# A change to a kernel

A Trainium2 kernel in raw Bass. Each change is traced through the code before it is run; then its result is given, and at the end why.

## The inputs

From the reference program:

~~~python
kernel_name = 'mk_gnn_preln_d4_gnn_r8_69f7ee'
~~~

The reference program's inputs, by name, type and shape:

~~~text
x: float32 [12500, 64]
src: int32 [200000]
dst: int32 [200000]
edge_attr_16: float32 [200000, 16]
edge_type_8: int32 [200000]
edge_weight: float32 [200000]
edge_weight1: float32 [200000, 1]
node_type_4: int32 [12500]
L0_gnn_Wk: float32 [4, 64, 64]
L0_gnn_Wq: float32 [4, 64, 64]
L0_gnn_Wv: float32 [4, 64, 64]
L0_gnn_Wa: float32 [4, 64, 64]
L0_gnn_rel_att: float32 [4, 8, 16, 16]
L0_gnn_rel_msg: float32 [4, 8, 16, 16]
L0_gnn_rel_pri: float32 [4, 8]
L1_gnn_Wa: float32 [64, 64]
L1_gnn_att_w: float32 [128, 1]
L1_gnn_Wg: float32 [64, 64]
L1_gnn_gate_w: float32 [192, 1]
L2_gnn_coeff: float32 [64, 4]
L3_gnn_W1: float32 [144, 64]
L3_gnn_b1: float32 [64]
L3_gnn_W2: float32 [144, 64]
L3_gnn_b2: float32 [64]
L3_gnn_W3: float32 [144, 64]
L3_gnn_b3: float32 [64]
~~~

## The kernel

This version passes the check below. Parts that the changes do not touch are left out, as marked.

~~~python
from contextlib import ExitStack
import numpy as np
import concourse.bass as bass
from concourse import mybir
ALU = mybir.AluOpType
ACT = mybir.ActivationFunctionType
AX = mybir.AxisListType.X
F32 = mybir.dt.float32
BF16 = mybir.dt.bfloat16
F16 = mybir.dt.float16
I32 = mybir.dt.int32
U32 = mybir.dt.uint32
P = 128
N = 12500
E = 200000
D = 64
H = 4
# ... lines 18 to 21 left out
T = -(-N // P)
# ... lines 23 to 25 left out
CN = 46
J = -(-E // (P * CN)) * CN
NCN = J // CN
C = 23
NC = J // C
# ... lines 31 to 34 left out
C1 = C + 1
HF = D // 2
GRP = 14
assert T % GRP == 0
GROUPS = T // GRP
LNG = 8
LNGS = -(-T // LNG)
HOT = GROUPS * P // 2
# ... lines 43 to 45 left out
RING = 28
STEP = 4
SHARE = 5
assert STAT <= P and J % STEP == 0 and RING % STEP == 0
# ... lines 50 to 52 left out
ROUND = float(3 * 2 ** 22)
R0 = D + 2 * H
R1 = D + 3 + D
R3 = D + ED
G1 = 2 * D + 2
K17 = D + ED + 1
BATCH = 3
UNIT = 8
ARENA = 25600
# ... lines 62 to 67 stand in the diff
def wait(eng, sem, value):
    if isinstance(value, int) and value <= 0:
        return
    eng.wait_ge(sem, value)
    if not isinstance(value, int) and eng is CARRIER.get("sync"):
        eng.sem_inc(CARRIER["passed"], 1)
CARRIER = {}
# ... lines 75 to 81 left out
def sl(i, scale, offset, size):
    start = i * scale + offset
    return slice(start, start + size) if isinstance(start, int) else bass.ds(start, size)
class Gnn:
    pass
def bc(ap, shape):
    return ap.to_broadcast(shape)
def alloc(nc, ctx):
    g = Gnn()
    def sb(name, shape, dt=F32):
        return ctx.enter_context(nc.sbuf_tensor(name, shape, dt))
    def dram(name, shape, dt=F32):
        return nc.dram_tensor(name, shape, dt, kind="Internal").ap()
# ... lines 95 to 104 stand in the diff
    g.end_i = sb("end_i", [P, T], I32)
    g.deg = sb("deg", [P, T])
    g.onehot_type = sb("types", [P, T, NT])
    g.ident = sb("ident", [P, P])
    g.allT = sb("allT", [P, P])
    g.penT = sb("penT", [P, P])
    g.iota = sb("iota", [P, P])
    g.iota_b = sb("iota_b", [P, P], BF16)
    g.Wkv = sb("Wkv", [P, 2, P])
    g.Wq = sb("Wq", [P, 2, D])
    g.Wout = sb("Wout", [P, NT * D])
    g.Wrel = sb("Wrel", [P, ET, P])
    g.W1 = sb("W1", [P, 132])
    g.w2row = sb("w2row", [P, D])
    g.a2row = sb("a2row", [P, D])
    g.spread_poly = sb("spread_poly", [P, GRP * D])
    g.Wz = sb("Wz", [P, 3, D])
    g.Wt = sb("Wt", [P, 3, D])
    g.E17 = sb("E17", [P, T, ED + 1])
# ... lines 124 to 126 left out
    def new_pool_sem(name):
        made.append(ctx.enter_context(nc.semaphore(f"pool{len(made)}_{name}")))
# ... lines 129 to 138 left out
    g.tab3 = dram("tab3", [NP, D])
# ... lines 140 to 144 left out
def new_sem(nc, ctx, name):
    handle = ctx.enter_context(nc.semaphore(name))
# ... lines 147 to 158 left out
def view(g, at, *shape, dt=F32):
    n = int(np.prod(shape))
    if dt in (BF16, F16):
        ap = g.arena[:, at:at + -(-n // 2)].bitcast(dt)[:, 0:n]
        end = at + -(-n // 2)
    else:
        ap = g.arena[:, at:at + n]
        end = at + n
        if dt != F32:
            ap = ap.bitcast(dt)
    assert end <= ARENA, end
    if len(shape) == 2:
        ap = ap.rearrange("p (a b) -> p a b", b=shape[1])
# ... lines 172 to 177 stand in the diff
    return flat[first * J:last * J].rearrange("(p j) -> p j", j=J)
NORM_OPS = 8
def norm_buffers(g, at):
    xs, at = view(g, at, GRP, D)
    mean, at = view(g, at, GRP)
    var, at = view(g, at, GRP)
    return (xs, mean, var), at
def norm_cols(nc, dve, g, i, bufs, s_n, s_root):
    v = nc.vector
    xs, mean, var = bufs
    cols, full = sl(i, GRP, 0, GRP), [P, GRP, D]
# ... lines 189 to 191 left out
    v.tensor_reduce(mean, xs, AX, ALU.add).then_inc(s_n, 1)
    done(2)
    v.tensor_tensor(g.H[:, cols, :], g.X[:, cols, :], mean.unsqueeze(2).to_broadcast(full), ALU.subtract)\
# ... lines 195 to 198 left out
    v.tensor_reduce(var, xs, AX, ALU.add).then_inc(s_n, 1)
# ... lines 200 to 204 left out
    v.scalar_tensor_tensor(out=g.H[:, cols, :], in0=g.H[:, cols, :], scalar=0.0,
                           in1=var.unsqueeze(2).to_broadcast(full), op0=ALU.max, op1=ALU.mult).then_inc(s_n, 1)
# ... lines 207 to 209 left out
def first_phase(nc, ctx, g, a):
    sem = lambda n: new_sem(nc, ctx, "fp_" + n)
    s_pad, s_din, s_xin, s_ein, s_w, s_wlate, s_wconv, s_zero = map(sem, (
        "pad", "dst_in", "x_in", "edges_in", "weights_in", "late_weights_in", "conv_weights_in", "zeroed"))
    s_const, s_dst, s_prep, s_diff, s_oh, s_samp, s_less, s_taken, s_seg = map(sem, (
        "const", "dst_stored", "search_prepared", "differences", "row_steps", "row_samples", "less", "samples_taken", "segments"))
    s_att, s_attT, s_rel, s_wrel, s_late, s_lv, s_all = map(sem, (
        "att_turned", "att_copied", "att_multiplied", "relations", "late_products", "late_copied", "flags"))
    s_n, s_root, s_hm, s_tr, s_ht, s_kv, s_kvc, s_q, s_tab, s_tca, s_qdone = map(sem, (
        "norm", "root", "masked", "turned", "turned_copied", "kv", "kv_copied", "q_copied", "tab", "tab_copied", "q_stored"))
    s_start, s_look, s_d, s_one = map(sem, ("starts", "ends_stored", "d", "types"))
# ... lines 221 to 240 left out
    at = 0
    q, at = view(g, at, T, D)
    sq = q
    hm, at = view(g, at, GROUP, NT * D)
    ht, kv, tb = ([None] * 2 for _ in range(3))
    tb[0], at = view(g, at, 2, ET, 2 * D)
    ht[0], at = view(g, at, 4 * P)
    for b in range(2):
        kv[b], at = view(g, at, 2 * P)
    zeros, at = view(g, at, J)
    prev, at = view(g, at, 1, dt=I32)
    ty, at = view(g, at, T, dt=I32)
    tyf, at = view(g, at, T)
    ht[1], _ = view(g, at, 4 * P)
    att, at = view(g, at, ET, D)
    pri, at = view(g, at, ET)
    waT, at = view(g, at, 2 * D)
    vecs, at = view(g, at, 8)
    a2cols, at = view(g, at, P)
    steps_at = at
    steps, at = view(g, at, PART * PARTS, dt=BF16)
    attT, _ = view(g, at, ET, D)
    iota_i, at = view(g, at, PART, dt=I32)
    iota_h, at = view(g, at, PART, dt=F16)
# ... lines 265 to 267 left out
    begin_i, at = view(g, at, PARTS, dt=I32)
    begin, at = view(g, at, PARTS)
    heads, at = view(g, at, 1)
    limits, at = view(g, at, PARTS)
    bits, at = view(g, at, SEGS, dt=I32)
    samp, at = view(g, at, 2, S1, dt=BF16)
    delta, at = view(g, at, 2, S1, dt=BF16)
    dm, at = view(g, at, P)
    dm_b, at = view(g, at, P, dt=BF16)
    node_i, at = view(g, at, T1, dt=I32)
    node, at = view(g, at, T1)
    row, at = view(g, at, T1)
    inner_seg, at = view(g, at, T1)
    seg_i, at = view(g, at, T1, dt=I32)
    position, at = view(g, at, T1)
    part_i, at = view(g, at, 1, dt=I32)
    part, at = view(g, at, 1)
    look, at = view(g, at, 1, dt=I32)
    f, at = view(g, at, 8)
# ... lines 287 to 293 left out
    src, idx8 = g.src[:, :], g.spread[:, :].bitcast(I32)
# ... lines 295 to 299 left out
    with ExitStack() as inner:
        bank = lambda n: inner.enter_context(nc.psum_tensor("fp_" + n, [P, 512], F32))
        ps_t = bank("turn")
# ... lines 303 to 310 left out
        def _(sp):
# ... lines 312 to 334 left out
            for rows, width in ((g.rows0, R0), (g.rows1, R1), (g.rows3, R3), (g.rows3b, D)):
                sp.dma_start(rows[EP:EP + P, :], zeros[:, 0:width]).then_inc(s_zero, 16)
                sp.dma_start(rows[EP + P:EP + P + 1, :], zeros[0:1, 0:width]).then_inc(s_zero, 16)
            def blank(piece):
                sp.dma_start(blanks[:, piece, :], zeros.unsqueeze(1).to_broadcast([P, 2, J])).then_inc(s_zero, 16)
# ... lines 340 to 373 left out
        def _(pool):
            pool.memset(g.ident[:, :], 0.0).then_inc(s_const, 1)
            pool.iota(iota_i, pattern=[[1, PART]], base=0, channel_multiplier=0).then_inc(s_const, 1)
            pool.iota(begin_i, pattern=[[PART, PARTS]], base=0, channel_multiplier=0).then_inc(s_const, 1)
            pool.iota(node_i, pattern=[[1, T1]], base=0, channel_multiplier=T).then_inc(s_const, 1)
            pool.iota(part_i, pattern=[[0, 1]], base=0, channel_multiplier=1).then_inc(s_const, 1)
            pool.wait_ge(s_const, 5)
            pool.affine_select(out=g.ident[:, :], in_=g.ident[:, :], compare_op=ALU.not_equal, fill=1.0,
                               base=0, pattern=[[-1, P]], channel_multiplier=1).then_inc(s_const, 1)
            pool.wait_ge(s_const, 6)
            pool.affine_select(out=dm, in_=g.ident[:, :], compare_op=ALU.not_equal, fill=-1.0,
                               base=1, pattern=[[-1, P]], channel_multiplier=1).then_inc(s_const, 1)
# ... lines 386 to 404 left out
        def _(act):
# ... lines 406 to 435 left out
            def copy_turned(i, y):
                act.wait_ge(s_tr, i * PER + (y + 1))
                wait(act, s_kv, i * PER + (y - 1))
                nc.scalar.copy(ht[y % 2], ps_t[:, :]).then_inc(s_ht, 1)
            def copy_kv(i, y):
# ... lines 441 to 443 left out
                nc.scalar.copy(kv[b], ps_k[b][:, 0:2 * P]).then_inc(s_kvc, 1)
# ... lines 445 to 473 left out
        def _(pe):
# ... lines 475 to 479 left out
            for n, ts in enumerate(RUNS):
                wait(pe, s_less, n - 1)
                for slot, t in enumerate(ts):
                    rows = steps[:, t:t + (P - 1) * T + 1:T]
# ... lines 484 to 494 left out
            def turn(i, y):
                if y % PER == 0:
                    pe.wait_ge(s_hm, i + (1 + y // PER))
                wait(pe, s_ht, i * PER + y)
                for z in range(2):
                    for k in range(2):
                        to = (2 * z + k) * P
                        ins = nc.tensor.transpose(ps_t[:, to:to + P], hm[:, 2 * (y % PER) + z, 2 * k * D:2 * k * D + 2 * D],
                                                  g.ident[:, :])
                ins.then_inc(s_tr, 1)
            def project(i, y):
                b = y % 2
                pe.wait_ge(s_ht, i * PER + (y + 1))
# ... lines 508 to 551 left out
            nc.tensor.transpose(ps_w[0:D, P:P + D], g.W1[0:D, 0:D], g.ident[0:D, 0:D]).then_inc(s_late, 1)
# ... lines 553 to 557 left out
        def _(dve):
# ... lines 559 to 568 left out
            v.memset(g.pre[96:P, LAST:J], 0.0).then_inc(s_pad, 1)
# ... lines 570 to 598 left out
            def count_less(n):
                ts = RUNS[n]
                v.tensor_reduce(inner_seg[:, ts[0]:ts[-1] + 1], less[n % 2][:, 0:len(ts), :], AX, ALU.add).then_inc(s_taken, 1)
            for n, ts in enumerate(RUNS):
# ... lines 603 to 606 left out
                v.tensor_tensor(less[n % 2][:, 0:k, :], samples[n % 2][:, 0:k, 0:SEGS],
                                node[:, ts[0]:ts[-1] + 1].unsqueeze(2).to_broadcast([P, k, SEGS]), ALU.is_lt).then_inc(s_less, 1)
# ... lines 609 to 619 left out
            v.tensor_scalar(row, row, float(J), None, ALU.mult).then_inc(s_d, 1)
# ... lines 621 to 623 left out
            def norm_sum(n, ts):
                v.tensor_reduce(mean[:, ts], g.X[:, ts, :], AX, ALU.add).then_inc(s_n, 1)
# ... lines 626 to 632 left out
            def norm_var(n, ts):
# ... lines 634 to 636 left out
                v.tensor_reduce(var[:, ts], sq[:, ts, :], AX, ALU.add).then_inc(s_n, 1)
# ... lines 638 to 648 left out
            def body(i, n):
                wait(dve, s_tr, i * PER)
# ... lines 651 to 682 left out
            v.tensor_tensor(g.keep[:, 1:J], dst[:, 1:J], dst[:, 0:J - 1], ALU.is_equal).then_inc(s_all, 1)
# ... lines 684 to 686 left out
            v.tensor_reduce(f[:, 7:8], g.keep[:, :], AX, ALU.min).then_inc(s_all, 1)
# ... lines 688 to 693 left out
            v.tensor_tensor(window_l, window, node.unsqueeze(2).to_broadcast([P, T1, SEG]), ALU.is_lt).then_inc(s_d, 1)
            dve.wait_ge(s_d, 5)
            v.tensor_reduce(inner_seg, window_l, AX, ALU.add).then_inc(s_d, 1)
# ... lines 697 to 699 left out
            v.tensor_tensor(g.deg[:, :], position[:, 1:T1], position[:, 0:T], ALU.subtract).then_inc(s_d, 1)
            v.tensor_scalar(node, node, float(EP), None, ALU.add)
            v.tensor_scalar(ends, position[:, 1:T1], 1.0 + EP, None, ALU.subtract).then_inc(s_d, 1)
# ... lines 703 to 705 left out
            v.tensor_tensor(start, position[:, 0:T], node[:, 0:T], ALU.subtract).then_inc(s_d, 1)
# ... lines 707 to 711 left out
            v.tensor_scalar(g.end_i[:, :], ends, float(EP), None, ALU.add).then_inc(s_start, 1)
# ... lines 713 to 717 left out
            v.tensor_scalar(f[:, 1:2], part, float(J), float(J), ALU.mult, ALU.add)
# ... lines 719 to 721 left out
            v.tensor_tensor(f[:, 4:5], f[:, 0:1], f[:, 2:3], ALU.subtract).then_inc(s_d, 1)
            dve.wait_ge(s_d, 13)
            v.tensor_tensor(f[:, 5:6], f[:, 3:4], g.keep[:, 0:1], ALU.mult).then_inc(s_d, 1)
# ... lines 725 to 729 left out
            v.tensor_copy(g.allT[:, :], ps_w[:, 0:P]).then_inc(s_all, 1)
            v.tensor_copy(a2cols[0:D, :], vecs[0:D, 1:2].to_broadcast([D, P]))
            v.tensor_copy(waT[0:D, 0:D], ps_w[0:D, P:P + D])
            v.tensor_copy(waT[0:D, D:2 * D], ps_w[0:D, P:P + D]).then_inc(s_lv, 1)
            dve.wait_ge(s_all, 5)
            v.tensor_scalar(g.penT[:, :], g.allT[:, :], 1.0, BIG, ALU.subtract, ALU.mult)
            dve.wait_ge(s_late, 2)
# ... lines 737 to 747 stand in the diff
                .then_inc(s_gath[b], 16)
def store_rows(eng, i, b, rows, width, out, s_rows, s_stored):
    wait(eng, s_rows, i * 2 + (b + 1))
    dest = rows[0:EP, :].rearrange("(p j) f -> p j f", p=P)[:, sl(i, 2 * C, b * C, C), 0:width]
    eng.dma_start(dest, out[b]).then_inc(s_stored[b], 16)
def to_psum(nc, act, copies, s_flags):
    for to, of in copies:
        ins = nc.scalar.copy(to, of)
    ins.then_inc(s_flags, 1)
def attention_edges_phase(nc, ctx, g):
    sem = lambda n: new_sem(nc, ctx, "ae_" + n)
    s_init, s_qt, s_qe, s_prod, s_score, s_max, s_diff, s_args, s_exp, s_half, s_second, s_wtd, s_rows = map(sem, (
        "init", "q_taken", "q_spread", "products", "scores", "maxima", "diffs", "exp_args", "exps", "first_half",
        "second_exps", "weighted", "rows"))
    s_qin, s_st, s_copied, s_chained, s_cm, s_qc = map(sem, ("q_in", "stored", "copied", "chained", "carried", "q_carried"))
    s_gath = [pool_sem(g, f"gathered{b}") for b in range(2)]
    s_first = pool_sem(g, "first")
    s_flags, s_den = sem("flags"), sem("weights")
    at = 0
# ... lines 767 to 769 left out
    qin, at = view(g, at, C, D)
    out, at = view(g, at, C, R0)
    qt, at = view(g, at, D, C1)
    mix, at = view(g, at, D, C1)
    a_, at = view(g, at, C, H)
    args_flat, at = view(g, at, 2 * C1 * H)
    args = args_flat.rearrange("p (a b h) -> p a b h", a=2, h=H)
    wts, at = view(g, at, C, H)
    ends, at = view(g, at, 2, 2 * H)
# ... lines 779 to 781 left out
    with nc.psum_tensor("ae_keep", [P, HF * C1], F32) as keep, nc.psum_tensor("ae_work", [P, HF * C1], F32) as work, \
            nc.psum_tensor("ae_prob", [P, C, H], F32) as prob_t, nc.Block() as block:
        prob = prob_t[:, :, :]
        keeps = keep[:, :].rearrange("p (f j) -> p f j", j=C1)
# ... lines 786 to 793 left out
        def _(sp):
# ... lines 795 to 800 left out
            wait(sp, s_copied, NC)
            sp.dma_start(dest[:, (NC - 1) * C:NC * C, 0:R0], out).then_inc(s_st, 16)
            wait(sp, s_st, 16 * NC)
        @block.scalar
        def _(act):
            def take(c):
                cols = slice(c * C, c * C + C)
                wait(act, s_prod, 2 * c)
                nc.scalar.copy(keeps[:, :, 1:C1], g.keep[:, cols].unsqueeze(1).to_broadcast([P, HF, C])).then_inc(s_flags, 1)
                act.wait_ge(s_qin, 16 * (c + 1))
                nc.scalar.copy(qt[:, :, 1:C1], qin.rearrange("p j f -> p f j")).then_inc(s_qt, 1)
# ... lines 812 to 817 left out
            for c in range(NC):
# ... lines 819 to 826 left out
                act.wait_ge(s_rows, c + 1)
                nc.scalar.copy(mix[:, :, 0], mix[:, :, C]).then_inc(s_chained, 1)
                nc.scalar.copy(out[:, :, 0:D].rearrange("p j f -> p f j"), mix[:, :, 1:C1]).then_inc(s_copied, 1)
        @block.vector
        def _(dve):
# ... lines 832 to 843 left out
            for c in range(NC):
# ... lines 845 to 851 left out
                for x in range(2):
# ... lines 853 to 858 left out
                    if x == 0:
                        dve.wait_ge(s_gath[b], (c // 2 + 1) * 16 * C)
# ... lines 861 to 878 left out
                v.tensor_tensor(args[:, 1, 1:C1], a_, out[:, :, D + H:R0], ALU.subtract).then_inc(s_diff, 1)
# ... lines 880 to 886 left out
                v.tensor_tensor(mix[:, :, 1:C1].rearrange("p (h d) j -> p j h d", h=H),
                                kv[:, :, D:2 * D].rearrange("p j (h d) -> p j h d", h=H),
                                prob.unsqueeze(3).to_broadcast([P, C, H, HS]), ALU.mult).then_inc(s_wtd, 1)
                dve.wait_ge(s_den, c + 1)
                dve.wait_ge(s_wtd, c + 1)
                for x in range(2):
# ... lines 893 to 901 left out
                    ins.then_inc(s_rows if x else s_half, 1)
                dve.wait_ge(s_rows, c + 1)
    return out
def carry_phase(nc, ctx, g, tag, rows, width, last, soft, peak=None):
    sem = lambda n: new_sem(nc, ctx, tag + "_" + n)
    s_v, s_pe, s_a, s_put = map(sem, ("v", "pe", "a", "put"))
    s_row = pool_sem(g, "fixed_rows")
    at = ARENA - 13 * (P + 2)
    bufs = []
    for _ in range(11):
        x, at = view(g, at, P + 1)
        bufs.append(x)
    rep, carry_m, carry_s, decay, own, own_s, back_m, back_s, top, row_rep, peak_carry = bufs
    row, _ = view(g, ARENA - 13 * (P + 2) - 140, width)
    with nc.psum_tensor(tag + "_t", [P, 512], F32) as ps, nc.psum_tensor(tag + "_b", [P, 512], F32) as pb, \
# ... lines 917 to 920 left out
        def _(pool):
# ... lines 922 to 925 left out
            pool.indirect_dma_start(out=rows, out_offset=fix, in_=row, in_offset=None).then_inc(s_row, 16)
# ... lines 927 to 936 left out
        def _(pe):
# ... lines 938 to 940 left out
            if group2:
                k0, k = group2
                nc.tensor.transpose(ps[0:k, 2 * P:3 * P], last[:, k0:k0 + k], g.ident[:, :]).then_inc(s_pe, 1)
            else:
                nc.tensor.transpose(ps[0:count, 2 * P:3 * P], last[:, 0:count], g.ident[:, :]).then_inc(s_pe, 1)
# ... lines 946 to 952 left out
        def _(act):
            act.wait_ge(s_v, 6)
            nc.scalar.activation(decay[0:count, 0:P], decay[0:count, 0:P], ACT.Exp)
            nc.scalar.activation(own[0:count, 0:P], own[0:count, 0:P], ACT.Exp).then_inc(s_a, 1)
# ... lines 957 to 960 left out
        def _(dve):
# ... lines 962 to 983 left out
            v.tensor_tensor(own_s[0:count, 0:P], ps[0:count, 0:P], own[0:count, 0:P], ALU.mult).then_inc(s_v, 1)
# ... lines 985 to 994 left out
            v.tensor_tensor(back_m[:, 0:count], pb[:, 0:count], top[:, 0:count], ALU.subtract).then_inc(s_v, 1)
# ... lines 996 to 1005 left out
def attention_end_phase(nc, ctx, g, agg):
    sem = lambda n: new_sem(nc, ctx, "ao_" + n)
    s_v, s_msg, s_tr, s_ht, s_mm, s_x = map(sem, ("v", "messages", "turned", "turned_copied", "multiplied", "x"))
    s_sel, s_half, s_upd = map(sem, ("selected", "halves", "updates"))
    s_n, s_root, s_dot, s_s2 = map(sem, ("norm", "root", "dots", "s2"))
    s_hmm, s_rows, s_gate, s_tabd = map(sem, ("h_multiplied", "table_rows", "gate", "tabd"))
    s_tab = [sem(f"tab{b}") for b in range(2)]
    s_end = [pool_sem(g, f"ends{n}") for n in range(GROUPS)]
# ... lines 1014 to 1016 left out
    at = T * R0
    sel, at = view(g, at, GRP, NT * D)
    ht, rows, msg = ([None] * 2 for _ in range(3))
    for b in range(2):
        ht[b], at = view(g, at, 4, P)
        rows[b], at = view(g, at, GRP, W)
        msg[b], at = view(g, at, GRP, D)
    den, at = view(g, at, GRP, H)
    upd, at = view(g, at, GRP, D)
    dots, at = view(g, at, GRP, D)
    norm, at = norm_buffers(g, at)
# ... lines 1028 to 1036 left out
    with ExitStack() as inner:
        bank = lambda n: inner.enter_context(nc.psum_tensor("ao_" + n, [P, 512], F32))
        ps_t = [bank(f"t{b}") for b in range(2)]
        ps_o = [[bank(f"o{b}{z}") for z in range(2)] for b in range(2)]
# ... lines 1041 to 1155 left out
        def _(pe):
            def turn(n, pair, ys):
                wait(pe, s_ht, n - 1)
                for slot, y in enumerate(ys):
                    ins = nc.tensor.transpose(ps_t[n % 2][:, slot * P:slot * P + P], pair(y), g.ident[:, :])
                ins.then_inc(s_tr, 1)
# ... lines 1162 to 1200 left out
def turn_pairs(pe, act, i, turn, multiply, copy, s_ready, s_tr, s_ht, s_mm, free=False):
# ... lines 1202 to 1220 left out
def gated_edges_phase(nc, ctx, g):
    sem = lambda n: new_sem(nc, ctx, "ge_" + n)
    s_init, s_x, s_max, s_diff, s_args, s_exp, s_wtd, s_rows = map(sem, (
# ... lines 1224 to 1226 left out
    s_gath = [pool_sem(g, f"gathered{b}") for b in range(2)]
    at = 0
    rin = [None] * 2
    for b in range(2):
        rin[b], at = view(g, at, C, G1)
    out, at = view(g, at, C, R1)
    peak, at = view(g, at, D, C1)
    mix, at = view(g, at, D, C1)
    e, at = view(g, at, C)
    u, at = view(g, at, C)
    args, at = view(g, at, 2, C1)
    wts, at = view(g, at, C)
    ends, at = view(g, at, 2, 3)
# ... lines 1240 to 1242 left out
    fv, at = view(g, at, 1)
    dest = g.rows1[0:EP, :].rearrange("(p j) f -> p j f", p=P)
    with nc.psum_tensor("ge_pen", [P, HF * C1], F32) as pen_flat, nc.psum_tensor("ge_decay", [P, HF * C1], F32) as decay_flat, \
            nc.psum_tensor("ge_small", [P, 2, C], F32) as few, nc.Block() as block:
        pens = pen_flat[:, :].rearrange("p (f j) -> p f j", j=C1)
        decays = decay_flat[:, :].rearrange("p (f j) -> p f j", j=C1)
        pen, decay = pens[:, 0, 1:C1], decays[:, 0, 1:C1]
        pre, prob = few[:, 0, :], few[:, 1, :]
# ... lines 1251 to 1349 left out
def gated_end_phase(nc, ctx, g, a, agg):
    sem = lambda n: new_sem(nc, ctx, "po_" + n)
    s_v, s_a, s_n, s_root, s_g, s_gsum = map(sem, ("v", "a", "norm", "root", "g", "g_sums"))
    s_pad, s_load, s_tabd, s_sin, s_w, s_prep = map(sem, ("pad", "load", "tabd", "spread_in", "w", "prepared"))
    s_scan, s_d, s_hot, s_hot_lo, s_stat, s_cnt = map(sem, ("spread", "data", "hot", "hot_lo", "stationary", "counted"))
    s_piece, s_left = sem("pieces"), sem("left")
# ... lines 1356 to 1363 left out
    at = T * R1
    prod, at = view(g, at, GRP, D)
    rden, at = view(g, at, GRP)
    deg1, at = view(g, at, GRP)
    mean, at = view(g, at, GRP)
    gate, at = view(g, at, GRP)
    norm, at = norm_buffers(g, at)
    early = at
    at = early
    hi, at = view(g, at, J)
    lo, at = view(g, at, J, dt=BF16)
    w6, at = view(g, at, J)
    iota_hi, at = view(g, at, HOT, dt=F16)
    iota_lo, at = view(g, at, LOW, CN, dt=BF16)
    second, at = view(g, at, D)
    mask, at = view(g, at, GRP)
    fv, at = view(g, at, 1)
    one, at = view(g, at, 1)
# ... lines 1382 to 1386 left out
    quot, at = view(g, 0, J)
    near_q, at = view(g, at, J)
    assert at <= early
    ring, at = view(g, 0, RING, HOT, dt=BF16)
    hot_lo, piece, left = ([None] * 2 for _ in range(3))
    for b in range(2):
        hot_lo[b], at = view(g, at, LOW, CN, dt=BF16)
        piece[b], at = view(g, at, PIECES, CN, dt=BF16)
        left[b], at = view(g, at, 3, CN)
    second_wide, at = view(g, at, 2 * P, CN, dt=BF16)
    assert at <= early
    flat = g.H[:, :, :].rearrange("p t f -> p (t f)")
    wide = [flat[:, 0:P * CN].bitcast(BF16).rearrange("p (a c) -> p a c", c=CN), second_wide]
    stat = [[wide[b][:, x * P:x * P + STAT, :].rearrange("p (a l) c -> p a l c", l=GRP) for x in range(2)] for b in range(2)]
    assert P * CN <= T * D
    at = 0
    u_sb, at = view(g, at, GROUPS, P)
# ... lines 1404 to 1412 left out
    with ExitStack() as inner:
        bank = lambda n: inner.enter_context(nc.psum_tensor("po_" + n, [P, 512], F32))
        ps_u = inner.enter_context(nc.psum_tensor("po_u", [P, 2, 512], F32))
# ... lines 1416 to 1468 left out
        def _(act):
# ... lines 1470 to 1473 left out
            def pieces(c, i):
# ... lines 1475 to 1480 left out
                else:
                    act.wait_ge(s_left, 2 * c + i)
                    ins = nc.scalar.copy(piece[b][:, 3 * i:3 * i + 3, :], left[i - 1][:, :, :])
                ins.then_inc(s_piece, 1)
# ... lines 1485 to 1488 left out
            def near(m):
# ... lines 1490 to 1511 left out
            nc.scalar.copy(u_sb[0:STAT, 1:GROUPS:2, 1:P:2], u_of(0)[:, 4:GROUPS, :]).then_inc(s_u, 1)
# ... lines 1513 to 1534 left out
        def _(pe):
            for c in range(NCN):
                pe.wait_ge(s_stat, c + 1)
                for j in range(CN):
# ... lines 1539 to 1541 left out
                    else:
                        pe.wait_ge(s_hot, n + 1 - n // SHARE)
# ... lines 1544 to 1556 left out
        def _(dve):
# ... lines 1558 to 1561 left out
            def body(i):
# ... lines 1563 to 1594 left out
                v.tensor_reduce(gs[:, cols], g.H[:, cols, :], AX, ALU.add).then_inc(s_gsum, 1)
            for i in range(GROUPS):
                body(i)
            v.tensor_scalar(quot, g.src[:, :], 1.0 / LOW, 0.5 / LOW - 0.5, ALU.mult, ALU.add).then_inc(s_prep, 1)
# ... lines 1599 to 1601 left out
            v.tensor_copy(iota_lo, g.iota[:, 0:LOW].unsqueeze(2).to_broadcast([P, LOW, CN])).then_inc(s_prep, 1)
            dve.wait_ge(s_prep, 2)
            v.tensor_scalar(near_q, quot, ROUND, None, ALU.add).then_inc(s_prep, 1)
            dve.wait_ge(s_prep, 3)
            v.tensor_scalar(hi, near_q, ROUND, None, ALU.subtract).then_inc(s_prep, 1)
# ... lines 1607 to 1618 left out
            v.tensor_tensor(g.spread_poly[0:STAT, :].rearrange("p (l f) -> p l f", f=D),
                            mask[0:STAT, :].unsqueeze(2).to_broadcast([STAT, GRP, D]),
                            second[0:STAT, :].unsqueeze(1).to_broadcast([STAT, GRP, D]), ALU.mult).then_inc(s_prep, 1)
            def lows(c):
                wait(dve, s_stat, c - 1)
                cols = slice(c * CN, c * CN + CN)
                v.tensor_tensor(hot_lo[c % 2], iota_lo, lo[:, cols].unsqueeze(1).to_broadcast([P, LOW, CN]),
                                ALU.is_equal).then_inc(s_hot_lo, 1)
            def leave(c, i):
                b, cols = c % 2, slice(c * CN, c * CN + CN)
                dve.wait_ge(s_piece, 3 * c + i)
                if i == 1:
                    for k in range(3):
                        ins = v.tensor_tensor(left[0][:, k, :], data[k][:, cols], piece[b][:, k, :], ALU.subtract)
                else:
                    ins = v.tensor_tensor(left[1], left[0], piece[b][:, 3:6, :], ALU.subtract)
                ins.then_inc(s_left, 1)
            def stationary(c):
# ... lines 1637 to 1639 left out
                dve.wait_ge(s_piece, 3 * c + 3)
# ... lines 1641 to 1645 left out
            def hot(n):
# ... lines 1647 to 1650 left out
                v.tensor_scalar(ring[:, n % RING, :], iota_hi, hi[:, n:n + 1], None, ALU.is_equal).then_inc(s_hot, 1)
# ... lines 1652 to 1689 left out
            v.tensor_copy(u_sb[0:STAT, 0:GROUPS:2, 1:P:2], u_of(1)[:, 3:GROUPS, :]).then_inc(s_u, 1)
            def centre(n):
# ... lines 1692 to 1698 left out
                v.tensor_reduce(mu[:, tiles], x, AX, ALU.add).then_inc(s_mean, 1)
# ... lines 1700 to 1704 left out
            def spread_of(n):
# ... lines 1706 to 1708 left out
                v.tensor_reduce(var[:, tiles], sq[n % 2][:, 0:k, :], AX, ALU.add).then_inc(s_g, 1)
# ... lines 1710 to 1721 left out
def units_of(sizes):
# ... lines 1723 to 1727 left out
    assert first == T
    return units
def conv_layer(nc, ctx, g, a, k, out_rows):
    sem = lambda n: new_sem(nc, ctx, f"cv{k}_" + n)
    s_init, s_flags, s_rows = map(sem, ("init", "flags", "rows"))
    s_in, s_copied, s_st, s_chained = map(sem, ("taken", "copied", "stored", "chained"))
    s_scaled, s_tr, s_ht, s_mm, s_z = map(sem, ("scaled", "turned", "turned_copied", "multiplied", "z"))
    s_last, s_chain, s_back, s_put, s_degs, s_zx = map(sem, ("last_turned", "chain", "carry_back", "put", "degs", "zx"))
    s_ctr, s_cht, s_cmm, s_sum, s_relu, s_out = map(sem, (
        "rows_turned", "rows_copied", "rows_multiplied", "summed", "relu", "out"))
    s_ea = [sem(f"attrs{b}") for b in range(2)]
# ... lines 1739 to 1744 stand in the diff
    s_end = [pool_sem(g, f"ends{n}") for n in range(len(units))]
    width = R3 if k == 0 else D
    table_rows = g.rows3 if k == 0 else g.rows3b
    K_Z = D if k == 0 else K17
    K_T = K17 if k == 0 else D
    at = 0
    rin, ea, hd = ([None] * 2 for _ in range(3))
    for b in range(2):
        rin[b], at = view(g, at, C, D)
    rows, at = view(g, at, C, width)
    for b in range(2):
        ea[b], at = view(g, at, C, ED)
    chain, at = view(g, at, width, C1)
    z, at = view(g, at, T, D)
    turned = UNIT * P // (2 if paired else 1)
    for b in range(2):
        hd[b], at = view(g, at, K17)
    ht = [None] * ring
    for b in range(ring):
# ... lines 1764 to 1785 stand in the diff
            pool.wait_ge(s_put, 1)
            pool.indirect_dma_start(out=table_rows, out_offset=fix, in_=row, in_offset=None).then_inc(s_row, 16)
            pool.wait_ge(s_row, 32)
            pool.wait_ge(s_last, 1)
            for n, tiles in enumerate(units):
                for t in tiles:
                    ends = bass.IndirectOffsetOnAxis(ap=g.end_i[:, t:t + 1].bitcast(U32), axis=0)
                    pool.indirect_dma_start(out=cat[:, t, 0:width], out_offset=None, in_=table_rows, in_offset=ends)\
                        .then_inc(s_end[n], 16)
        @block.sync
        def _(sp):
            def load_attrs(c):
                b = c % 2
                cols = slice(c * C, c * C + C)
# ... lines 1800 to 1812 left out
            for c in range(NC):
                wait(sp, s_in, c + 1)
# ... lines 1815 to 1817 left out
                sp.dma_start(dest[:, c * C:c * C + C, :], rows).then_inc(s_st, 16)
# ... lines 1819 to 1839 left out
        @block.scalar
        def _(act):
            def take(c):
                b, cols = c % 2, slice(c * C, c * C + C)
                act.wait_ge(s_init, 2)
                wait(act, s_rows, c)
                nc.scalar.copy(keeps[:, :, 1:C1], g.keep[:, cols].unsqueeze(1).to_broadcast([P, HF, C])).then_inc(s_flags, 1)
# ... lines 1847 to 1853 stand in the diff
                nc.scalar.copy(chain[:, 0:D, 1:C1], rin[b].rearrange("p j f -> p f j")).then_inc(s_in, 1)
            def give(c):
                act.wait_ge(s_rows, c + 1)
                wait(act, s_st, 16 * c)
                nc.scalar.copy(rows.rearrange("p j f -> p f j"), chain[:, :, 1:C1]).then_inc(s_copied, 1)
            def scale(t):
                b = t % 2
                wait(act, s_tr, t - 1)
                ins = nc.scalar.activation(hd[b][:, 0:D], g.H[:, t, :], ACT.Copy, scale=g.deg[:, t:t + 1])
                if k:
                    ins = nc.scalar.copy(hd[b][:, D:K17], g.E17[:, t, :])
                ins.then_inc(s_scaled, 1)
            def copy_turned(t):
# ... lines 1867 to 1877 stand in the diff
                for t in range(c * BATCH, min(c * BATCH + BATCH, T)):
                    if t + 1 < T:
                        scale(t + 1)
                    copy_turned(t)
                    if t:
                        copy_z(t - 1)
                if c * BATCH < T <= c * BATCH + BATCH:
# ... lines 1885 to 1891 left out
            depth = P if paired else K_T
            for q, tiles in enumerate(units):
                n = len(tiles) * P // (2 if paired else 1)
                act.wait_ge(s_ctr, q + 1)
                wait(act, s_cmm, q - ring + 1)
                nc.scalar.copy(ht[q % ring][0:depth, 0:n], ps_t[q % ring][0:depth, 0:n]).then_inc(s_cht, 1)
                if q and k < 2:
                    relu(q - 1)
            if k < 2:
                relu(len(units) - 1)
        @block.tensor
        def _(pe):
            def turn(t):
# ... lines 1905 to 1920 stand in the diff
            pe.wait_ge(s_chain, 2)
            nc.tensor.transpose(ps_t[1][:, 0:width], carry[0:width, 0:P], g.ident[0:width, 0:width]).then_inc(s_back, 1)
            pe.wait_ge(s_z, T)
            pe.wait_ge(s_put, 1)
            if k == 0:
                pe.wait_ge(s_degs, 1)
            def turn_rows(q):
                tiles = units[q]
                pe.wait_ge(s_end[q], 16 * len(tiles))
                wait(pe, s_cht, q - ring + 1)
                if paired:
                    for x, t in enumerate(tiles[::2]):
                        ins = nc.tensor.transpose(ps_t[q % ring][:, x * P:x * P + P], cat[:, t:t + 2, :].rearrange("p a f -> p (a f)"),
                                                  g.ident[:, :])
                else:
                    for x, t in enumerate(tiles):
                        ins = nc.tensor.transpose(ps_t[q % ring][0:K_T, x * P:x * P + P], cat[:, t, :], g.ident[:, :])
                ins.then_inc(s_ctr, 1)
            def multiply_rows(q):
                pe.wait_ge(s_cht, q + 1)
                wait(pe, s_sum, q - ring + 1)
                if paired:
                    for x in range(len(units[q]) // 2):
                        ins = nc.tensor.matmul(ps_o[q % ring][:, x * P:x * P + P], ht[q % ring][:, x * P:x * P + P],
                                               g.Wkv[:, k - 1, :], start=True, stop=True)
                else:
                    for x in range(len(units[q])):
                        ins = nc.tensor.matmul(ps_o[q % ring][:, x * D:x * D + D], ht[q % ring][0:K_T, x * P:x * P + P],
                                               g.Wt[0:K_T, k, :], start=True, stop=True)
# ... lines 1950 to 1952 left out
            for q in range(ring - 1):
                turn_rows(q)
            for q in range(len(units)):
                if q + ring - 1 < len(units):
                    turn_rows(q + ring - 1)
                multiply_rows(q)
        @block.vector
        def _(dve):
            v = nc.vector
            if paired:
# ... lines 1963 to 1973 stand in the diff
                    f1 = min(f0 + HF, width)
                    part = flat[:, f0 * C1:f1 * C1]
                    ins = v.tensor_tensor_scan(out=part, data0=keep[:, 0:(f1 - f0) * C1], data1=part, initial=0.0,
                                               op0=ALU.mult, op1=ALU.add)
                ins.then_inc(s_rows, 1)
            dve.wait_ge(s_last, 1)
            v.tensor_tensor_scan(out=carry[0:width, 1:P + 1], data0=g.allT[0:width, :], data1=ps_t[0][0:width, 0:P],
                                 initial=0.0, op0=ALU.mult, op1=ALU.add).then_inc(s_chain, 1)
            if k == 0:
                dve.wait_ge(s_st, 16 * NC)
                v.tensor_copy(cat[:, :, K17 - 1], g.deg[:, :]).then_inc(s_degs, 1)
            dve.wait_ge(s_back, 1)
            dve.wait_ge(s_row, 16)
            v.tensor_tensor(row, row, ps_t[1][:, 0:width], ALU.add).then_inc(s_put, 1)
            dve.wait_ge(s_z, T)
# ... lines 1989 to 2000 left out
def graph_layers(nc, a, out):
    with ExitStack() as whole:
        g = alloc(nc, whole)
        CARRIER["sync"] = nc.sync
        CARRIER["passed"] = whole.enter_context(nc.semaphore("sync_passed"))
# ... lines 2006 to 2046 left out
~~~

## The check

Each version is built for the chip and then run in the instruction-level simulator with its race detector on. The run must end, and the outputs must be finite and agree with the reference within bounds. A version can fail by a data race, a semaphore race, a deadlock, NaN or inf, wrong values, a read of memory that it has not written, or a refusal by the build. The simulator fills memory that was never written with NaN and refuses most reads of bytes that still belong to an earlier tile. The race detector takes semaphore waits and drains, with what follows from them, as order. Queue order serves between TensorE's matmuls and transposes, except in the row-tile case below; on another engine it does not order a compute instruction's write after an earlier compute instruction's read, whatever the distance. It also counts as data races, when nothing orders them, two engines on one PSUM bank and 32-partition quadrant, reads included; two matmuls from different row tiles of one tiling mode into one bank and quadrant; and two Pool instructions in which different Q7 cores both read or both write the same 16 partitions, the cores being counted from each operand's start partition. A wait on an engine's compute instruction covers its earlier compute instructions. Most reads of SBUF or PSUM bytes last written under another tensor's name are refused, padding included.

## Change 1, to the kernel above

~~~diff
--- before.py
+++ after.py
@@ -62,6 +62,12 @@
 SEG = 32
 SEGS = -(-J // SEG)
 JP = SEGS * SEG
+OWN = 3
+POOLED = C - OWN
+FINE = 7
+COARSE = T // FINE
+HOTS = 4
+assert FINE * COARSE == T and FINE * D <= 512 and COARSE * P < 2 ** 11
 PART = 1569
 PARTS = 8
 assert PART * PARTS > P * T and 2 * (SEGS + 1) <= 512
@@ -95,10 +101,9 @@
     g.X = sb("X", [P, T, D])
     g.H = sb("Hn", [P, T, D])
     g.keep = sb("keep", [P, J])
-    g.pen = sb("pen", [P, J])
-    g.pre = sb("pre", [P, J])
+    g.edges = sb("edges", [P, 3 * J])
+    g.pen, g.pre, g.spread = (g.edges[:, x * J:x * J + J] for x in range(3))
     g.src = sb("src", [P, J], I32)
-    g.spread = sb("spread", [P, J])
     g.first = sb("first", [P, 1], I32)
     g.fix = sb("fix", [P, 1], I32)
     g.start_i = sb("start_i", [P, T], I32)
@@ -172,6 +177,16 @@
     if len(shape) == 3:
         ap = ap.rearrange("p (a b c) -> p a b c", b=shape[1], c=shape[2])
     return ap, end
+def edge_view(g, at, *shape, dt=F32):
+    n = int(np.prod(shape))
+    words = -(-n // 2) if dt in (BF16, F16) else n
+    assert at + words <= 3 * J, at
+    ap = g.edges[:, at:at + words]
+    if dt != F32:
+        ap = ap.bitcast(dt)[:, 0:n]
+    if len(shape) == 2:
+        ap = ap.rearrange("p (a b) -> p a b", b=shape[1])
+    return ap, at + words
 def kept_dst(g):
     return view(g, ARENA - JP, JP, dt=I32)[0]
 def rows_of(flat, first, last):
@@ -737,11 +752,11 @@
             v.tensor_copy(g.W1[:, 2 * D:2 * D + 1], ps_w[:, 256:257])
             v.tensor_copy(g.W1[:, 2 * D + 2:2 * D + 3], ps_w[:, 257:258])
             v.tensor_copy(g.a2row[:, :], ps_w[:, 260:260 + D])
-def gather_columns(pool, table, idx, rows, s_gath, s_rows):
+def gather_columns(pool, table, idx, rows, s_gath, s_rows, columns=C):
     for c in range(NC):
         b = c % 2
         wait(pool, s_rows, c - 1)
-        for j in range(C):
+        for j in range(columns):
             at = c * C + j
             pool.indirect_dma_start(out=rows[b][:, j, :], out_offset=None, in_=table,
                                     in_offset=bass.IndirectOffsetOnAxis(ap=idx[:, at:at + 1].bitcast(U32), axis=0))\
@@ -1739,6 +1754,8 @@
     s_gath = [pool_sem(g, f"gathered{b}") for b in range(2)]
     s_row = pool_sem(g, "fixed_rows")
     s_blank, s_pair = sem("pair_blank"), sem("pair_in")
+    s_code, s_piece, s_left, s_wide, s_hot, s_col, s_masked, s_own = map(sem, (
+        "codes", "pieces", "left", "codes_turned", "hot", "own_multiplied", "own_masked", "own_rows"))
     paired = k > 0
     units = units_of([UNIT] * 11 + [4, 4, 2])
     ring = 3 if paired else 2
@@ -1764,22 +1781,50 @@
         ht[b], at = view(g, at, turned)
     carry, at = view(g, at, P + 1)
     row, at = view(g, at, width)
-    cat, at = view(g, at, T, K_T)
+    cat, _ = view(g, at, T, K_T)
+    piece = [None] * 3
+    for x in range(3):
+        piece[x], at = view(g, at, T, D, dt=BF16)
+    hot = [None] * HOTS
+    near = 0
+    for b in range(HOTS):
+        hot[b], near = edge_view(g, near, COARSE, P, dt=BF16)
+    coarse, near = edge_view(g, near, NC, OWN)
+    fine, near = edge_view(g, near, NC, OWN)
+    code, near = edge_view(g, near, COARSE)
+    code_i, near = edge_view(g, near, COARSE, dt=I32)
+    masked, near = edge_view(g, near, FINE, D)
+    coarse_flat, fine_flat = (x.rearrange("p c k -> p (c k)") for x in (coarse, fine))
+    OWNED = NC * OWN
+    LEAD = HOTS - 1
+    PIECE_ORDER = [(x, s - x) for s in range(GROUPS + 2) for x in range(3) if 0 <= s - x < GROUPS]
+    LEFT_ORDER = [(x, s - x) for s in range(GROUPS + 1) for x in range(2) if 0 <= s - x < GROUPS]
+    def piece_turn(x, n):
+        return PIECE_ORDER.index((x, n))
+    def left_turn(x, n):
+        return LEFT_ORDER.index((x - 1, n))
     last = rows[:, C - 1, :]
     dest = table_rows[0:EP, :].rearrange("(p j) f -> p j f", p=P)
     flat = a["edge_attr_16"]
     attrs = flat[0:(P - 1) * J, :].rearrange("(p j) f -> p j f", j=J)
     last_attrs = flat[(P - 1) * J:E, :].rearrange("(p j) f -> p j f", j=LAST)
     with ExitStack() as inner:
-        bank = lambda n, w=512: inner.enter_context(nc.psum_tensor(f"cv{k}_{n}", [P, w], F32))
-        keep = bank("keep", HF * C1)
-        keeps = keep[:, :].rearrange("p (f j) -> p f j", j=C1)
-        ps_t = [bank(f"t{b}", turned) for b in range(ring)]
-        ps_o = [bank(f"o{b}") for b in range(ring)]
+        banks = inner.enter_context(nc.psum_tensor(f"cv{k}_banks", [P, 8 * 512], F32))
+        bank = lambda n, w=512: banks[:, n * 512:n * 512 + w]
+        keep = bank(0, HF * C1)
+        keeps = keep.rearrange("p (f j) -> p f j", j=C1)
+        own = [bank(2 + b, FINE * D) for b in range(2)]
+        wide = bank(4, P)
+        ps_u = [bank(5 + b, P) for b in range(2)]
+        ps_z = bank(7, D)
+        ps_t = [bank(b * (turned // 512), turned) for b in range(ring)]
+        ps_o = [bank(ring * (turned // 512) + b) for b in range(ring)]
         block = inner.enter_context(nc.Block())
         @block.gpsimd
         def _(pool):
-            gather_columns(pool, g.tab3, g.src, rin, s_gath, s_in)
+            if k == 0:
+                pool.iota(code_i, pattern=[[1, COARSE]], base=0, channel_multiplier=COARSE).then_inc(s_code, 1)
+            gather_columns(pool, g.tab3, g.src, rin, s_gath, s_in, columns=POOLED)
             fix = bass.IndirectOffsetOnAxis(ap=g.fix[:, 0:1].bitcast(U32), axis=0)
             pool.wait_ge(s_st, 16 * NC)
             pool.indirect_dma_start(out=row, out_offset=None, in_=table_rows, in_offset=fix).then_inc(s_row, 16)
@@ -1847,7 +1892,8 @@
                 if c:
                     nc.scalar.copy(chain[:, :, 0], chain[:, :, C]).then_inc(s_chained, 1)
                     act.wait_ge(s_chained, c)
-                act.wait_ge(s_gath[b], (c // 2 + 1) * 16 * C)
+                act.wait_ge(s_gath[b], (c // 2 + 1) * 16 * POOLED)
+                act.wait_ge(s_own, (c + 1) * OWN)
                 if k == 0:
                     act.wait_ge(s_ea[b], 16 * sum(2 + (LAST > x * C) for x in range(b, c + 1, 2)))
                     nc.scalar.copy(chain[:, D:R3, 1:C1], ea[b].rearrange("p j f -> p f j"))
@@ -1867,11 +1913,17 @@
                 b = t % 2
                 act.wait_ge(s_tr, t + 1)
                 wait(act, s_mm, t - 1)
-                nc.scalar.copy(ht[b][0:K_Z, 0:P], ps_t[b][0:K_Z, 0:P]).then_inc(s_ht, 1)
+                nc.scalar.copy(ht[b][0:K_Z, 0:P], ps_u[b][0:K_Z, :]).then_inc(s_ht, 1)
             def copy_z(t):
-                b = t % 2
                 act.wait_ge(s_mm, t + 1)
-                nc.scalar.copy(z[:, t, :], ps_o[b][:, 0:D]).then_inc(s_z, 1)
+                nc.scalar.copy(z[:, t, :], ps_z).then_inc(s_z, 1)
+            def piece_of(x, n):
+                cols = slice(n * GRP, n * GRP + GRP)
+                if x:
+                    act.wait_ge(s_left, left_turn(x, n) + 1)
+                nc.scalar.copy(piece[x][:, cols, :], (z if x else g.H)[:, cols, :]).then_inc(s_piece, 1)
+            for x, n in PIECE_ORDER:
+                piece_of(x, n)
             scale(0)
             for c in range(NC):
                 take(c)
@@ -1905,16 +1957,42 @@
                 b = t % 2
                 pe.wait_ge(s_scaled, t + 1)
                 wait(pe, s_ht, t - 1)
-                nc.tensor.transpose(ps_t[b][0:K_Z, 0:P], hd[b][:, 0:K_Z], g.ident[:, :]).then_inc(s_tr, 1)
+                nc.tensor.transpose(ps_u[b][0:K_Z, :], hd[b][:, 0:K_Z], g.ident[:, :]).then_inc(s_tr, 1)
+            def own_terms(c):
+                for t in range(c * BATCH, min(c * BATCH + BATCH, T)):
+                    b = t % 2
+                    if t + 1 < T:
+                        turn(t + 1)
+                    pe.wait_ge(s_ht, t + 1)
+                    wait(pe, s_z, t)
+                    nc.tensor.matmul(ps_z, ht[b][0:K_Z, 0:P], g.Wz[0:K_Z, k, :], start=True, stop=True)\
+                      .then_inc(s_mm, 1)
+            def widen(n):
+                wait(pe, s_hot, n)
+                nc.tensor.transpose(wide, coarse_flat[:, n:n + 1].to_broadcast([P, P]), g.ident[:, :]).then_inc(s_wide, 1)
+            def own_column(n):
+                pe.wait_ge(s_hot, n + 1)
+                wait(pe, s_masked, n - 1)
+                for q in range(COARSE):
+                    for x in range(3):
+                        ins = nc.tensor.matmul(own[n % 2], hot[n % HOTS][:, q, :],
+                                               piece[x][:, q * FINE:q * FINE + FINE, :].rearrange("p a f -> p (a f)"),
+                                               start=(q == 0 and x == 0), stop=(q == COARSE - 1 and x == 2))
+                ins.then_inc(s_col, 1)
+            if k == 0:
+                pe.wait_ge(s_code, 5)
+            for n in range(LEAD + 1):
+                widen(n)
             turn(0)
-            for t in range(T):
-                b = t % 2
-                if t + 1 < T:
-                    turn(t + 1)
-                pe.wait_ge(s_ht, t + 1)
-                wait(pe, s_z, t - 1)
-                nc.tensor.matmul(ps_o[b][:, 0:D], ht[b][0:K_Z, 0:P], g.Wz[0:K_Z, k, :], start=True, stop=True)\
-                  .then_inc(s_mm, 1)
+            pe.wait_ge(s_piece, len(PIECE_ORDER))
+            for c in range(NC):
+                for i in range(OWN):
+                    n = c * OWN + i
+                    own_column(n)
+                    if n + LEAD + 1 < OWNED:
+                        widen(n + LEAD + 1)
+                    if c and i == 1:
+                        own_terms(c - 1)
             pe.wait_ge(s_copied, NC)
             pe.wait_ge(s_ht, T)
             nc.tensor.transpose(ps_t[0][0:width, 0:P], last, g.ident[:, :]).then_inc(s_last, 1)
@@ -1963,11 +2041,52 @@
                 v.memset(g.Wkv[:, k - 1, :], 0.0).then_inc(s_blank, 1)
             for b in range(2):
                 v.memset(ea[b], 0.0)
+            if k == 0:
+                columns = g.src[:, :].rearrange("p (c j) -> p c j", j=C)[:, :, POOLED:C]
+                v.tensor_scalar(coarse, columns, 1.0 / FINE, 0.5 / FINE - 0.5, ALU.mult, ALU.add).then_inc(s_code, 1)
+                dve.wait_ge(s_code, 2)
+                v.tensor_copy(code, code_i)
+                v.tensor_scalar(coarse, coarse, ROUND, None, ALU.add).then_inc(s_code, 1)
+                dve.wait_ge(s_code, 3)
+                v.tensor_scalar(coarse, coarse, ROUND, None, ALU.subtract).then_inc(s_code, 1)
+                dve.wait_ge(s_code, 4)
+                v.scalar_tensor_tensor(out=fine, in0=coarse, scalar=float(-FINE), in1=columns, op0=ALU.mult, op1=ALU.add)\
+                 .then_inc(s_code, 1)
+                dve.wait_ge(s_code, 5)
             v.memset(carry[:, 0:1], 0.0).then_inc(s_chain, 1)
             v.memset(chain[:, :, 0], 0.0).then_inc(s_init, 1)
             v.memset(keeps[:, :, 0], 0.0).then_inc(s_init, 1)
+            def leave(x, n):
+                cols = slice(n * GRP, n * GRP + GRP)
+                dve.wait_ge(s_piece, piece_turn(x, n) + 1)
+                v.tensor_tensor(z[:, cols, :], (z if x else g.H)[:, cols, :], piece[x][:, cols, :], ALU.subtract)\
+                 .then_inc(s_left, 1)
+            def one_hot(n):
+                dve.wait_ge(s_wide, n + 1)
+                wait(dve, s_col, n - HOTS + 1)
+                v.tensor_tensor(hot[n % HOTS], wide.unsqueeze(1).to_broadcast([P, COARSE, P]),
+                                code.unsqueeze(2).to_broadcast([P, COARSE, P]), ALU.is_equal).then_inc(s_hot, 1)
+            def own_row(n):
+                c, i = divmod(n, OWN)
+                dve.wait_ge(s_col, n + 1)
+                wait(dve, s_own, n)
+                v.scalar_tensor_tensor(out=masked, in0=g.iota[:, 0:FINE].unsqueeze(2).to_broadcast([P, FINE, D]),
+                                       scalar=fine_flat[:, n:n + 1], in1=own[n % 2].rearrange("p (a f) -> p a f", f=D),
+                                       op0=ALU.is_equal, op1=ALU.mult).then_inc(s_masked, 1)
+                dve.wait_ge(s_masked, n + 1)
+                wait(dve, s_in, c - 1)
+                v.tensor_reduce(rin[c % 2][:, POOLED + i, :], masked.rearrange("p a f -> p f a"), AX, ALU.add).then_inc(s_own, 1)
+            for n in range(LEAD):
+                one_hot(n)
+            for x, n in LEFT_ORDER:
+                leave(x, n)
             flat = chain.rearrange("p f j -> p (f j)")
             for c in range(NC):
+                for i in range(OWN):
+                    n = c * OWN + i
+                    if n + LEAD < OWNED:
+                        one_hot(n + LEAD)
+                    own_row(n)
                 dve.wait_ge(s_flags, c + 1)
                 dve.wait_ge(s_in, c + 1)
                 for f0 in range(0, width, HF):
~~~

### Trace

1. The diff, hunk by hunk.
- Constants: OWN = 3, POOLED = 20, FINE = 7, COARSE = 14, HOTS = 4. T = 98, J = 34·46 = 1564, NC = 68, GROUPS = 7, OWNED = 204, LEAD = 3.
- alloc: `pen`, `pre`, `spread` become column slices of one tensor `edges`, [P, 4692].
- `edge_view`: new views into `edges`.
- `gather_columns`: a `columns` argument.
- conv_layer: eight new semaphores.
- Buffers: `piece[0..2]` (bf16) start where `cat` starts; `hot`, `coarse`, `fine`, `code`, `code_i`, `masked` lie in `edges`; one PSUM tensor of 8 banks; Pool iota at k == 0; Pool gathers 20 columns.
- `take`: waits count POOLED and `s_own`.
- ScalarE: copies from `ps_u`, `ps_z`; new `piece_of`.
- TensorE: the flat loop over T is replaced by `widen`, `own_column`, `own_terms`.
- VectorE: code arithmetic, `leave`, `one_hot`, `own_row`.

2. Slices of slices. `g.pre[96:P, LAST:J]` and `g.spread[:, :].bitcast(I32)` now index an access pattern, as arena views are indexed. All three share the name `edges`, and the byte total is unchanged. Uses of `pen`, `pre`, `spread` inside conv_layer or between layers are not printed.

3. Space. Edge views: 4·896 + 204 + 204 + 14 + 14 + 448 = 4468 words, within 4692. Arena at k == 0, with ED = 16 (`edge_attr_16`), R3 = 80, K17 = 81: rin 2944, rows 1840, ea 736, chain 1920, z 6272, hd 162, ht 2·1024, carry 129, row 80, together 16131; pieces 3·3136 = 9408 give 25539 ≤ 25600. At k > 0: 2944 + 1472 + 736 + 1536 + 6272 + 162 + 1536 + 129 + 64 = 14851, plus 9408 = 24259. The views fit.

4. Banks. keep is 32·24 = 768 words, banks 0 and 1; own 2, 3; wide 4; ps_u 5, 6; ps_z 7. At k == 0 ps_t is banks 0–1 and 2–3, ps_o 4, 5. At k > 0 ps_t is 0, 1, 2 and ps_o 3, 4, 5. A matmul into `own` writes 448 fp32, inside the one-bank limit of the Trainium skill, "PSUM — Partial Sum Buffer". Each `own` group has its bank alone, with `start` on its first matmul.

5. Codes. For src = 7m + r, src/7 + 0.5/7 − 0.5 = m + (r − 3)/7, which rounds to m; src = 12499 gives coarse 1785, fine 4. code[p, q] = 14p + q, and node p·98 + 7q + f has coarse 14p + q, matching `node_i` with `channel_multiplier=T`. `s_code`: iota and the first tensor_scalar give 2 in either order, and the wait for 2 needs both; then 3, 4, 5. At k > 0 the codes persist in `edges` under the same name. Does `code` have order before `one_hot`? Its copy precedes the instruction that raises `s_code` to 3, which VectorE waits for.

6. Pieces. PIECE_ORDER starts (0,0), (0,1), (1,0), (0,2), (1,1), (2,0); LEFT_ORDER starts (0,0), (0,1), (1,0). `piece_of(1,0)` waits `s_left` ≥ 1; `leave(0,0)` waits `s_piece` ≥ 1; `leave(1,0)` waits ≥ 3 and overwrites z only after piece 1 has read it; `piece_of(2,0)` waits `s_left` ≥ 3. No cycle forms. Its read of z from `leave(0,0)` follows through ScalarE's wait on `s_left` ≥ 1 before increment 3. TensorE waits for all 21 pieces, so `copy_z`, behind `s_mm`, overwrites z later. Three bf16 pieces carry the fp32 value of H; that `tab3` equals H is not printed.

7. `wide`, `hot`, `own`, `masked`. `widen(n)` waits `s_hot` ≥ n, so `one_hot(n−1)` has read bank 4. `one_hot(n)` waits `s_col` ≥ n − 3, freeing slot n % 4. `own_column(n)` waits `s_masked` ≥ n − 1, freeing `own[n % 2]`. `own_row(n)` waits `s_own` ≥ n before rewriting `masked`. Start: widen 0..3, one_hot 0..2, leaves, one_hot(3), own_column(0), widen(4), own_row(0), one_hot(4). Last: widen(203) at n = 199, one_hot(203) at n = 200. The reduce into `rin` waits `s_in` ≥ c − 1. The scalar_tensor_tensor has one PSUM tensor input, which is legal.

8. `ps_z`. One bank now, and the wait rose from t − 1 to `wait(pe, s_z, t)`: copy_z(t−1) has finished. Does the lookahead block? Matmul t needs s_z ≥ t; ScalarE runs copy_turned(t), then copy_z(t−1), which needs only s_mm ≥ t. turn(t+1) needs scale(t+1), issued before copy_turned(t). This closes.

9. Chunk coupling. TensorE issues `own_terms(c−1)` between columns 3c+1 and 3c+2. The loop body between `take(c)` and the batch, apart from the batch itself, is left out. If batch c follows take(c) in trip c: take(0) needs `s_own` ≥ 3, columns 0..2, with no own_terms in front. Batch 0: scale(1), copy_turned(0), scale(2), then copy_turned(1) needs turn(1), issued in own_terms(0) after column 4. Column 4 needs `s_masked` ≥ 3 and `s_hot` ≥ 5, both in chunk 0; column 3 likewise. widen(7) needs `s_hot` ≥ 7, that is one_hot(6), at n = 3 on VectorE, after the chunk-0 scan, which needs `s_flags`, `s_in` ≥ 1 from take(0), already done. widen(8) needs one_hot(7), after own_row(3), whose `s_in` wait is 0. So own_terms(0) is reached. take(1) needs column 5, after own_terms(0), whose last matmul t = 2 needs copy_z(1), inside batch 0. copy_z(2) comes in batch 1. Its turn(3) needs scale(3), issued at t = 2 in batch 0. Batch 32 covers t = 96, 97 and the tail condition copies z(97). own_terms(32) runs at c = 33, well before 67. No cycle in this order.

10. Aliases after the loop. `cat` over pieces: the gathers wait `s_last`, raised by a TensorE transpose behind all `own_column` matmuls. At k == 0 VectorE writes `cat[:, :, K17−1]` after `s_st` ≥ 16·NC and `s_last` ≥ 1. The transpose into ps_t[0] (bank 0, over keep) waits `s_copied` ≥ 68; give(67) waits `s_rows` ≥ 68, after the last scan read keep, and follows ScalarE's keep write, which the scan waited for. ps_t[1] at k == 0 is bank 2: VectorE's last `own` read precedes `s_chain` = 2. At k > 0 it is bank 1, closed the same way. `turn_rows` waits `s_put`, after VectorE's reads of ps_t[0], ps_t[1]. ps_o on banks 3, 4, 5 follows `s_put`, `s_ht` ≥ T and `s_z` ≥ T.

11. keep between trips. ScalarE writes `keeps` after `s_init` ≥ 2 and `s_rows` ≥ c; unchanged, on banks that nothing new touches in the loop. Every PSUM read is of bytes written in this layer under the name `banks`.

12. Removed waits: `s_z` ≥ t − 1 was replaced in step 8; `s_scaled`, `s_ht` waits stay. Conv-weight waits are not printed.

13. No printed line yields a fault. The riskiest access is the transpose into ps_t[0] over `keep`, closed by `pe.wait_ge(s_copied, NC)`. The Trainium skill does not say whether a broadcast transpose input is accepted. The forecast is a pass.

Verdict before the run: it passes the check (chance of passing: 72 in 100).

### Result

The version passed the check.

## Why change 1 passed

A near version failed with a data race:

~~~text
PsumBankConflict: PSUM bank conflict (core 0): DVE READ(cv0_banks) and the earlier PE WRITE(cv0_banks) both use PSUM bank 4, partitions 0-31, and nothing orders them: the earlier instruction is PE instruction #4455 and engine DVE is only synchronized with PE instructions through #4452.
Prior Instruction I-37679 :  PE Matmult out=[dt.float32@cv0_banks_set+2432:[[4096, 128], [1, 128]]] in=[dt.float32@ident_set:[[128, 128], [1, 128]], dt.float32@edges_set+3587:[[4692, 128], [0, 128]]] start_tensor_calc=True stop_tensor_calc=True is_transpose=True tile_size=(128, 128) tile_position=(0, 0)  update:S[cv0_codes_turned]++1
[cut]
~~~

From that version to this one (the hunks that bear on the fault; 5 others are left out):

~~~diff
--- before.py
+++ after.py
@@ -1814,7 +1815,7 @@
         keeps = keep.rearrange("p (f j) -> p f j", j=C1)
         own = [bank(2 + b, FINE * D) for b in range(2)]
-        wide = [banks[:, 4 * 512 + b * P:4 * 512 + b * P + P] for b in range(HOTS)]
-        ps_u = [banks[:, 5 * 512 + b * P:5 * 512 + b * P + P] for b in range(2)]
-        ps_z = [banks[:, 6 * 512 + b * D:6 * 512 + b * D + D] for b in range(2)]
+        wide = bank(4, P)
+        ps_u = [bank(5 + b, P) for b in range(2)]
+        ps_z = bank(7, D)
         ps_t = [bank(b * (turned // 512), turned) for b in range(ring)]
         ps_o = [bank(ring * (turned // 512) + b) for b in range(ring)]
@@ -1965,10 +1965,10 @@
                         turn(t + 1)
                     pe.wait_ge(s_ht, t + 1)
-                    wait(pe, s_z, t - 1)
-                    nc.tensor.matmul(ps_z[b], ht[b][0:K_Z, 0:P], g.Wz[0:K_Z, k, :], start=True, stop=True)\
+                    wait(pe, s_z, t)
+                    nc.tensor.matmul(ps_z, ht[b][0:K_Z, 0:P], g.Wz[0:K_Z, k, :], start=True, stop=True)\
                       .then_inc(s_mm, 1)
             def widen(n):
-                wait(pe, s_hot, n - HOTS + 1)
-                nc.tensor.transpose(wide[n % HOTS], coarse_flat[:, n:n + 1].to_broadcast([P, P]), g.ident[:, :]).then_inc(s_wide, 1)
+                wait(pe, s_hot, n)
+                nc.tensor.transpose(wide, coarse_flat[:, n:n + 1].to_broadcast([P, P]), g.ident[:, :]).then_inc(s_wide, 1)
             def own_column(n):
                 pe.wait_ge(s_hot, n + 1)
@@ -2065,5 +2065,5 @@
                 dve.wait_ge(s_wide, n + 1)
                 wait(dve, s_col, n - HOTS + 1)
-                v.tensor_tensor(hot[n % HOTS], wide[n % HOTS].unsqueeze(1).to_broadcast([P, COARSE, P]),
+                v.tensor_tensor(hot[n % HOTS], wide.unsqueeze(1).to_broadcast([P, COARSE, P]),
                                 code.unsqueeze(2).to_broadcast([P, COARSE, P]), ALU.is_equal).then_inc(s_hot, 1)
             def own_row(n):
~~~

The deciding rule: two engines may not use one PSUM bank and quadrant unordered, even at different columns. The check states it, and the Trainium skill, "PSUM — Partial Sum Buffer", agrees: guard by bank, not by address.

The near version packed four `wide` slots into bank 4 and guarded per slot with `wait(pe, s_hot, n - HOTS + 1)`, which is skipped for n ≤ 3. The message's output offset is 2432 = 4·512 + 3·128, slot 3. Its input `edges_set+3587` is `coarse` (4·896 = 3584) plus 3, so the write is `widen(3)`. VectorE was synchronized only through #4452, three instructions before #4455, so the read is likely `one_hot(0)`, which waits for `widen(0)` alone.

Here `wide = bank(4, P)` is a single buffer. `wait(pe, s_hot, n)` holds `widen(n)` until `one_hot(n−1)` has read it, and `dve.wait_ge(s_wide, n + 1)` holds `one_hot(n)` until the write is complete. The two engines strictly alternate on bank 4.

The near version also put both `ps_u` in bank 5 and both `ps_z` in bank 6, likely the same fault (not run). Now each `ps_u` has its own bank, and the single `ps_z` is guarded by `wait(pe, s_z, t)`.

The trace in hindsight. Step 7 decided it: `widen(n)` waits `s_hot` ≥ n, which frees bank 4. Steps 4 and 8 closed `ps_u` and `ps_z`. One sentence of step 9 is false: nothing is left out between `take(c)` and the batch, since line 1877, the last of that hunk, is `take(c)` and the batch loop is printed directly after it. The conclusion of step 9 stands. Step 13 ranked the ps_t[0] alias as riskiest, while the near version broke on bank 4.

Step 9 assumed the left-out tail copy of z(97). Step 3 inferred ED = 16. Steps 2, 6 and 12 noted unprinted lines.

The pass settles, for the check only: no deadlock, the arena fits, H's pieces give the `tab3` rows within bounds, no later use of the overwritten `edges` bytes harms the outputs, and the broadcast transpose input is accepted. Its behaviour on the chip is not run.

To carry over. When a change carves several slots out of one PSUM tensor, compute each slot's bank (fp32 column // 512). Then check that the waits order every TensorE write against the other engine's reads of that bank and quadrant, not only of the same slot.
